# A change to a kernel

A Trainium2 kernel in raw Bass. Each change is traced through the code before it is run; then its result is given, and at the end why.

## The inputs

From the reference program:

~~~python
kernel_name = 'mk_xattn_ffn_d2_seqx_r8_e7f5ba'
~~~

The reference program's inputs, by name, type and shape:

~~~text
x: float32 [16, 128, 256]
ctx_2048: float32 [16, 128, 256]
mask_Bx1x2048_fk1: float32 [16, 1, 256]
L0_xattn_ssm_kernel: float32 [16, 256]
L0_xattn_D: float32 [16]
L0_ffn_gate_w: float32 [1024, 256]
L0_ffn_gate_b: float32 [1024]
L0_ffn_val_w: float32 [1024, 256]
L0_ffn_val_b: float32 [1024]
L0_ffn_out_w: float32 [256, 1024]
L0_ffn_out_b: float32 [256]
L1_xattn_Wq: float32 [128, 128]
L1_xattn_bq: float32 [128]
L1_xattn_Wk: float32 [128, 128]
L1_xattn_bk: float32 [128]
L1_xattn_Wv: float32 [128, 128]
L1_xattn_bv: float32 [128]
L1_ffn_Wc: float32 [512, 256]
L1_ffn_temperature: float32 []
L1_ffn_genes: float32 [512, 32]
L1_ffn_Wd: float32 [256, 32]
L1_ffn_Wu: float32 [256, 32]
L1_ffn_norm_w: float32 [256]
L1_ffn_scale: float32 []
~~~

## The kernel

This version passes the check below. Parts that the changes do not touch are left out, as marked.

~~~python
from contextlib import ExitStack
import concourse.bass as bass
from concourse import mybir
F32 = mybir.dt.float32
BF16 = mybir.dt.bfloat16
U32 = mybir.dt.uint32
ALU = mybir.AluOpType
ACT = mybir.ActivationFunctionType
AX = mybir.AxisListType
P = 128
MAGIC = 12582912.0
LN_EPS = 1e-5
# ... lines 13 to 26 left out
def build(nc, a, out):
    B, C, L = a["x"].shape
    H, HD = a["ssm"].shape[0], C // a["ssm"].shape[0]
    HID = a["gate_w"].shape[0]
    G, GD = a["genes"].shape
    KL, KH, KG = L // P, HID // P, G // P
# ... lines 33 to 43 left out
    assert C == P and L == 2 * P and HD == 8 and K_ALL <= HALF and KG * GD == P
# ... lines 45 to 50 left out
    with ExitStack() as ctx:
# ... lines 52 to 55 left out
        pairs = [ctx.enter_context(nc.psum_tensor(f"pair{i}", [P, 1024], F32)) for i in range(2)]
        banks = [pair[:, 512 * i:512 * (i + 1)] for pair in pairs for i in range(2)]
        banks += [ctx.enter_context(nc.psum_tensor(f"bank{i}", [P, 512], F32)) for i in range(4, 8)]
        ident = sb("ident", [P, P])
        ident16 = sb("ident16", [P, P], BF16)
        half_neg = sb("half_neg", [P, 16])
        wgvT = sb("wgvT", [P, KL, 2 * HID], BF16)
        woT = sb("woT", [P, KH, L], BF16)
        wqkvT = sb("wqkvT", [P, 3, P])
        wcT = sb("wcT", [P, KL, G])
        wduT = sb("wduT", [P, 2 * L])
        genes = sb("genes", [P, KG, GD])
# ... lines 68 to 72 left out
        ones16 = sb("ones16", [P, P], BF16)
# ... lines 74 to 84 left out
        wdu_raw = sb("wdu_raw", [P, 2, 2, KG, GD])
# ... lines 86 to 127 left out
        def ring(n, tile, shape, dt=F32):
            return [inside(tile, shape, dt) for _ in range(n)]
# ... lines 130 to 138 left out
        den32 = [sb(f"den32_{k}", [P, 32]) for k in range(2)]
        x1 = ring(2, "ctx_all", [P, L])
        x1b = ring(2, "ctx_all", [P, L])
        xq = ring(2, "ctx_all", [P, L])
        xqT = inside("ctx_all", [P, KL, P], BF16)
        s6T = inside("ctx_all", [P, P], BF16)
        xn2 = inside("ctx_all", [P, L])
        hqT = inside("ctx_all", [P, KH, P], BF16)
        x2 = inside("ctx_all", [P, 6, L])
        selectors = inside("ctx_all", [P, 2, 4 * HD])
        tanh_g = inside("w_raw", [P, 512])
        val = ring(2, "w_raw", [P, 512])
        hid = inside("w_raw", [P, HID])
        QS = ring(3, "w_raw", [P, GRP, L], BF16)
        ctx_b += ring(NC - 2, "w_raw", [P, L])
        qk = inside("w_int0", [P, 2, L])
        qk_rest = inside("w_int0", [P, 2, L])
        qk_parts = [inside(f"w_int{k + 1}", [P, 3, 2, L], BF16) for k in range(2)]
        neg_max = inside("w_int1", [P, KL, H])
        nm_rest = inside("w_int1", [P, KL, H])
        nm_parts = inside("w_int1", [P, KL, 2, 3, GRP], BF16)
        nm_rows = inside("w_int2", [P, L], BF16)[0:6 * GRP, :]
        exprT = inside("w_int2", [P, P])
        probs = ring(4, "cT", [P, 2, L * KL])
        o_quad = [inside("qT", [P, 4, L]), kv_pair[:].rearrange("p k r j i -> p (k r j i)").rearrange("p (q l) -> p q l", l=L)]
        o_nat = ring(2, "qT", [P, L])
        o_den = ring(2, "qT", [P, L])
        x3 = ring(3, "qT", [P, L])
        xr = ring(3, "qT", [P, L])
        xrT = inside("qT", [P, KL, P])
        down = inside("qT", [P, L])
        logits = ring(2, "toep", [P, G])
        left = inside("toep", [P, G])
        e_all = inside("toep", [P, G])
        e_left = inside("toep", [P, G])
        w_top = inside("toep", [P, G])
        wT = inside("toep", [P, KG, P])
        dx = inside("toep", [P, L])
        dxu = inside("toep", [P, L])
        res = [sb(f"res{k}", [P, L]) for k in range(2)]
        best = sb("best", [P, TOPK])
        best_e = sb("best_e", [P, TOPK])
        made = {}
        def s(name):
            if name not in made:
                made[name] = ctx.enter_context(nc.semaphore(name))
            return made[name]
        (MEAN1, VAR1, RSTD1, NM1, MEAN2, VAR2, RSTD2, NM2, MEAN3, VAR3, RSTD3, NM3, QX, SX, SG, KAPPA, QH, RH, SH, SO,
         NB, WS, RS, R0) = range(24)
        def col(b, n, m=1):
            return st[:, b % 2, n:n + m]
        bank16 = [b[:].bitcast(BF16) for b in banks]
        M, SC, O, X5, X6, X7 = pairs[0], pairs[1], banks[4], banks[5], banks[6], banks[7]
        tops = [slice(HALF * j, HALF * j + K_MAX) for j in range(2)]
        stacks = [slice(HALF * j, HALF * j + K_ALL) for j in range(2)]
        turn5, turn6, turn7, turn_o = {}, {}, {}, {}
        LAST = B - 1
# ... lines 196 to 201 stand in the diff
        @block.tensor
        def _(pe):
            pe.wait_ge(s("ident_ready"), 1)
            pe.sem_inc(s("ident_ready"), -1)
            def sequence(n):
                kind, at = SEQUENCES[n]
                if kind == "x":
                    pe.wait_ge(s("xn_ready"), at + 1)
                    batches = [x_all[:, 2 * at + b, :] for b in range(2)]
                else:
                    pe.wait_ge(s("mirrored"), at + 1)
                    batches = [res[b][:] for b in range(2)]
                if n >= 2:
                    pe.wait_ge(s(f"seq_T{n % 2}_taken"), n // 2)
                for b in range(2):
                    for sh in range(KL):
                        to = (KL * b + sh) * P
                        mm = pe.transpose(banks[6 + n % 2][:, to:to + P], batches[b][:, sh * P:(sh + 1) * P], ident[:])
                mm.then_inc(s(f"seq_T{n % 2}_ready"), 1)
            def convolve(u):
                q, h = u // H, u % H
                pe.wait_ge(s("kv_ready"), u + 1)
                if u >= 2:
                    pe.wait_ge(s("conv_free"), u - 1)
                rhs = kv[u % 2].rearrange("p (s b) j i -> p s (b j i)", b=QB)
                bank, n = banks[2 + u % 2], QB * HD * HD
                for lh in range(KL):
                    for sh in range(lh + 1):
                        mm = pe.matmul(bank[:, lh * n:(lh + 1) * n], toep[:, h, (lh - sh) * P:(lh - sh + 1) * P],
                                       rhs[:, sh, :], start=(sh == 0), stop=(sh == lh))
                mm.then_inc(s("conv_ready"), 1)
            def later_convolve(m, j):
                u = H + PER * m + j
                if m >= 0 and u < UNITS:
                    convolve(u)
            def weights_T(n):
                pe.wait_ge(s("w_int_ready"), n + 1)
                for half in range(2):
                    if n:
                        pe.wait_ge(s("w_T_taken"), 2 * n + half - 1)
                    for m in range(8):
                        if n < 2:
                            at = (4 * half + m % 4) * L + (m // 4) * P
                        else:
                            at = (m % 2) * HID + (4 * half + m // 2) * P
                        mm = pe.transpose(bank16[half][:, m * P:(m + 1) * P], w_int[n][:, at:at + P], ident16[:])
                    mm.then_inc(s("w_T_ready"), 1)
            def in_weights(m, n):
                if m == 0:
                    weights_T(n)
            def out_weights(m):
                if m == 0:
                    weights_T(2)
            def projection_weights(m):
                if m != 0:
                    return
                pe.wait_ge(s("small_ready"), 1)
                pe.wait_ge(s("w_T_taken"), 6)
                for n in range(3):
                    pe.transpose(banks[0][:, n * P:(n + 1) * P], small_raw[:, n, :], ident[:])
                pe.wait_ge(s("mask_rows_in"), 16)
                for k in range(KL):
                    pe.transpose(banks[0][:, 3 * P + k * B:3 * P + (k + 1) * B], mask_rows[:, k * P:(k + 1) * P], ident[0:B, 0:B])
                for n in range(2):
                    for k in range(2):
                        mm = pe.transpose(banks[1][:, (2 * n + k) * P:(2 * n + k + 1) * P],
                                          wdu_raw[:, n, k].rearrange("p r g -> p (r g)"), ident[:])
                mm.then_inc(s("w_T_ready"), 1)
            def choice_weights(m):
                if m != 0:
                    return
                pe.wait_ge(s("w_T_taken"), 7)
                for dk in range(KL):
                    for k in range(KG):
                        mm = pe.transpose(banks[dk][:, k * P:(k + 1) * P], wc_raw[:, k, dk * P:(dk + 1) * P], ident[:])
                mm.then_inc(s("w_T_ready"), 1)
            for n in range(4):
                sequence(n)
            for u in range(H):
                if u in TOEP_AT:
                    pe.wait_ge(s(f"toep{TOEP_AT.index(u)}_in"), 16)
                convolve(u)
                if u == GAMMA_AT:
                    pe.wait_ge(s("ones_ready"), 1)
                    pe.wait_ge(s("abs_sum_ready"), 1)
                    pe.matmul(X5[:, 0:3], ones[:], abs_sum[:], start=True, stop=True).then_inc(s("gamma_sum_ready"), 1)
                if 2 <= u < 2 + len(SEQUENCES) - 4:
                    sequence(u + 2)
            def take5(*user):
                if turn5:
                    pe.wait_ge(s("x5_free"), len(turn5))
# ... lines 293 to 298 stand in the diff
                else:
                    pe.wait_ge(s("seq_T0_taken"), B // 2)
                turn6[user] = len(turn6) + 1
            def take7(*user):
                if turn7:
                    pe.wait_ge(s("x7_free"), len(turn7))
                else:
                    pe.wait_ge(s("seq_T1_taken"), B // 2)
                turn7[user] = len(turn7) + 1
            def take_o(*user):
                if turn_o:
                    pe.wait_ge(s("o_free"), len(turn_o))
                turn_o[user] = len(turn_o) + 1
            def transpose_y(b):
                if not live(b):
                    return
                pe.wait_ge(s("terms_summed"), H * (b // QB + 1))
                take7("y", b)
                for sh in range(KL):
                    mm = pe.transpose(X7[:, sh * P:(sh + 1) * P], yT[:, b // QB, sh, b % QB, :], ident[:])
                mm.then_inc(s("y_T_ready"), 1)
            def transpose_xq(b):
                if not live(b):
                    return
                pe.wait_ge(s("xq_ready"), b + 1)
                pe.wait_ge(s("s6_ready"), b + 1)
                take5("xq", b)
                for n in range(KL):
                    pe.transpose(X5[:, n * P:(n + 1) * P], xq[b % 2][:, n * P:(n + 1) * P], ident[:])
                pe.transpose(bank16[5][:, 2 * L:2 * L + P], s6[b % 2][:], ident16[:]).then_inc(s("xqT_filled"), 1)
            def ffn_in(bank, at):
                for k in range(KL):
                    pe.matmul(bank[:], xqT[:, k, :], wgvT[:, k, at:at + 512], start=(k == 0), stop=False)
                return pe.matmul(bank[:], s6T, b6[:, at:at + 512], start=False, stop=True)
            def gate(b, half):
                if not live(b):
                    return
                if b == 0 and half == 0:
                    pe.wait_ge(s("b6_loaded"), 16 * (2 * NT + 3))
                    pe.wait_ge(s("w_T_taken"), 4)
                take5("gate", b, half)
                ffn_in(X5, 512 * half).then_inc(s("gate_ready"), 1)
            def value(b, half):
                if not live(b):
                    return
                take6("value", b, half)
                ffn_in(X6, HID + 512 * half).then_inc(s("value_ready"), 1)
            def transpose_hidden(b):
                if not live(b):
                    return
                take5("hid", b)
                take6("hid", b)
                for half, bank in enumerate((X5, X6)):
                    pe.wait_ge(s("hq_ready"), 2 * b + half + 1)
                    for m in range(4):
                        n = 4 * half + m
                        mm = pe.transpose(bank[:, m * P:(m + 1) * P], hid[:, n * P:(n + 1) * P], ident[:])
                    mm.then_inc(s("hidT_filled"), 1)
            def ffn_product(b):
# ... lines 358 to 361 left out
                take5("ffn", b)
                for k in range(KH):
                    if k == KH // 2:
                        pe.wait_ge(s("x6_free"), turn6["hid", b])
                    mm = pe.matmul(X5[:, 0:L], hqT[:, k, :], woT[:, k, :], start=(k == 0), stop=(k == KH - 1))
# ... lines 367 to 377 left out
            def project_v(b):
# ... lines 379 to 384 left out
                take7("v", b)
                pe.matmul(X7[:, 0:KL * C], ones16[:], bv3[:].unsqueeze(1).broadcast_to([P, KL, C]), start=True, stop=False)
                for sh in range(KL):
                    cols = slice(sh * P, (sh + 1) * P)
                    mm = pe.matmul(X7[:, cols], ctx_b[b % NC][:, cols], wqkvT[:, 2, :], start=False, stop=(sh == KL - 1))
                mm.then_inc(s("v_bank_ready"), 1)
            def maxima(b, g):
                if not live(b):
                    return
                if b == 0 and g == 0:
                    pe.wait_ge(s("w_T_taken"), 8)
                if g == 0:
                    pe.wait_ge(s(f"qs{b % 3}_loaded"), 16 * 8 * (b // 3 + 1))
                if b or g:
                    pe.wait_ge(s("max_free"), GRP * b + g)
                for th in range(KL):
                    for j in range(2):
                        rows, at = tops[j], 2 * L * j + th * L
                        mm = pe.matmul(M[:, at:at + L], QS[b % 3][rows, g, th * P:(th + 1) * P], KS[b % 3][rows, g, :],
                                       start=True, stop=True)
                mm.then_inc(s("max_ready"), 1)
            def scores(b, g):
                if not live(b):
                    return
                if b == 0 and g == 0:
                    pe.wait_ge(s("conv_free"), UNITS)
                if g == 0:
                    pe.wait_ge(s(f"max_rows{b % 2}_loaded"), 32 * (b // 2 + 1))
                if b == LAST:
                    pe.wait_ge(s("max_free"), GRP * B)
                if b or g:
                    pe.wait_ge(s("scores_free"), GRP * b + (max(g - 1, 0) if b == LAST else g))
                for sh in range(KL):
                    for j in range(2):
                        rows, at = stacks[j], 2 * L * j + sh * L
                        mm = pe.matmul(score_bank(b, g)[:, at:at + L], KS[b % 3][rows, g, sh * P:(sh + 1) * P], QS[b % 3][rows, g, :],
                                       start=True, stop=True)
                mm.then_inc(s("scores_ready"), 1)
            def values(b, q):
                if not live(b):
                    return
                if q == 0:
                    pe.wait_ge(s("x7_free"), turn7["v", b])
                pe.wait_ge(s("scores_free"), GRP * b + 2 * q + 2)
                take_o("values", b, q)
                for sh in range(KL):
                    for jj in range(4):
                        mm = pe.matmul(O[32 * jj:32 * jj + 32, 0:L], v_aug[b % 2][:, sh, 4 * q + jj, :],
                                       probs[(2 * q + jj // 2) % 4][:, jj % 2, sh * L:(sh + 1) * L], start=(sh == 0), stop=(sh == 1))
                mm.then_inc(s("o_ready"), 1)
            def gather_attention(b, q):
                if b != LAST:
                    return
                if q == 0:
                    take6("attention", b)
                    pe.wait_ge(s("selectors_ready"), 2)
                pe.wait_ge(s("o_free"), turn_o["values", b, q])
                to = slice(32 * q, 32 * q + 32)
                pe.matmul(X6[to, L:2 * L], selectors[:, 1], o_quad[b % 2][:, q, :],
                          start=True, stop=True)
                pe.matmul(X6[to, 0:L], selectors[:, 0], o_quad[b % 2][:, q, :], start=True, stop=True
                          ).then_inc(s("attention_gathered"), 1)
# ... lines 447 to 456 stand in the diff
                pe.wait_ge(s("nm_parts_ready"), b + 1)
                take_o("maxima", b)
                for th in range(KL):
                    at = th * P
                    mm = pe.transpose(bank16[4][0:6 * GRP, at:at + P],
                                      nm_parts[:, th].rearrange("p j n g -> p (j n g)"), ident16[:])
                mm.then_inc(s("nm_T_ready"), 1)
            def transpose_xr(b):
# ... lines 465 to 503 stand in the diff
            for m in range(18):
                maxima(m - 7, 0)
                transpose_maxima(m - 8)
                gate(m - 2, 0)
                logits_product(m - 10)
                maxima(m - 7, 1)
                value(m - 2, 0)
                later_convolve(m - 2, 0)
                transpose_y(m)
                later_convolve(m - 2, 1)
                in_weights(m, 0)
                in_weights(m, 1)
                gate(m - 2, 1)
                scores(m - 8, 0)
                later_convolve(m - 2, 2)
                out_weights(m - 1)
                value(m - 2, 1)
                maxima(m - 7, 2)
                transpose_weights(m - 11)
                scores(m - 8, 1)
                later_convolve(m - 2, 3)
                project_qk(m - 5)
                projection_weights(m - 1)
                maxima(m - 7, 3)
                scores(m - 8, 2)
                transpose_xq(m - 1)
                later_convolve(m - 2, 4)
                values(m - 8, 0)
                scores(m - 8, 3)
                maxima(m - 7, 4)
                expressed(m - 11)
                scores(m - 8, 4)
                values(m - 8, 1)
                later_convolve(m - 2, 5)
                maxima(m - 7, 5)
                scores(m - 8, 5)
                down_up(m - 11)
                ffn_product(m - 3)
                scores(m - 8, 6)
                maxima(m - 7, 6)
                choice_weights(m - 2)
                later_convolve(m - 2, 6)
                values(m - 8, 2)
                scores(m - 8, 7)
                maxima(m - 7, 7)
                later_convolve(m - 2, 7)
                transpose_hidden(m - 2)
                transpose_xr(m - 9)
                values(m - 8, 3)
                project_v(m - 6)
            for m in range(18, B + 11):
                gate(m - 2, 0)
                maxima(m - 7, 0)
                transpose_maxima(m - 8)
                logits_product(m - 10)
                maxima(m - 7, 1)
# ... lines 560 to 574 left out
                expressed(m - 11)
# ... lines 576 to 580 left out
                down_up(m - 11)
# ... lines 582 to 597 left out
        def _(sp):
# ... lines 599 to 646 left out
            sp.dma_start(genes[:], a["genes"].rearrange("(k p) c -> p k c", p=P)).then_inc(s("genes_in"), 16)
# ... lines 648 to 677 left out
            def load_x(b):
                if not live(b):
                    return
                if b >= 2:
                    sp.wait_ge(s("x7_free"), turn7["y", b - 2])
# ... lines 683 to 739 left out
            def write_attention(b):
                if not live(b) or b == LAST:
# ... lines 742 to 749 left out
            def load_attention(b):
                if not live(b) or b == LAST:
# ... lines 752 to 761 left out
            def write_inverses(b):
                if not live(b) or b == LAST:
# ... lines 764 to 767 left out
            def spread_inverses(b):
                if not live(b) or b == LAST:
# ... lines 770 to 806 left out
        def _(pool):
            pool.memset(ident[:], 0.0)
# ... lines 809 to 812 left out
            for m in (ident, ident16):
# ... lines 814 to 838 left out
            def clear_operands():
# ... lines 840 to 843 left out
                pool.memset(ones16[:], 1.0)
# ... lines 845 to 930 left out
            def add_output_bias(b):
                if not live(b):
                    return
                pool.wait_ge(s("x7_free"), turn7["y", b])
                if b >= 2:
                    pool.wait_ge(s("x5_free"), turn5["ffn", b - 2])
# ... lines 937 to 961 left out
            def gate_times_value(b, half):
# ... lines 963 to 965 left out
                pool.wait_ge(s("x5_free"), turn5["gate", b, half])
# ... lines 967 to 998 left out
            def make_selectors(b):
                if b != LAST:
                    return
                by_head = ident[:].rearrange("p (j e) -> p j e", e=32)
# ... lines 1003 to 1005 left out
            def add_attention(b):
                if not live(b) or b == LAST:
# ... lines 1008 to 1013 left out
            def normalise_x3(b):
# ... lines 1015 to 1017 left out
                normalise(b, x3[b % 3], xr[b % 3], MEAN3, RSTD3, 1.0 + RMS_EPS, RMS_EPS * LN_EPS, 3, "xr_ready")
            def chosen_weights(b):
                if not live(b) or b == LAST:
# ... lines 1021 to 1024 left out
                pool.tensor_tensor(w_top, e_all, e_left, ALU.subtract).then_inc(s("w_ready"), 1)
            def down_times_xr(b):
                if not live(b) or b == LAST:
                    return
                pool.wait_ge(s("down_ready"), b + 1)
                if b >= 1:
                    pool.wait_ge(s("x7_free"), turn7["down_up", b - 1])
                pool.tensor_tensor(dx, down, xr[b % 3], ALU.mult).then_inc(s("dx_ready"), 1)
            def final_sum(b):
                if not live(b) or b == LAST:
                    return
                pool.wait_ge(s("x7_free"), turn7["down_up", b])
# ... lines 1037 to 1081 left out
        def _(act):
            def copy_query(n):
                i = SEQUENCES.index(("x", n))
                act.wait_ge(s(f"seq_T{i % 2}_ready"), i // 2 + 1)
                act.activation(qT[:, n // 2, :, 2 * n % QB:2 * n % QB + 2, :].rearrange("p s b c -> p b s c"),
                               banks[6 + i % 2][:].rearrange("p (b s c) -> p b s c", b=2, c=C), ACT.Copy
# ... lines 1088 to 1091 left out
            def mirror_context(n):
# ... lines 1093 to 1096 left out
                for b in range(2):
                    mm = act.activation(res[b][:].rearrange("p (k l) -> p k l", l=P),
                                        ctx_all[:, 2 * n + b, :].rearrange("p (k l) -> p k l", l=P)[:, :, ::-1], ACT.Copy)
# ... lines 1100 to 1123 left out
            def round_weights(n):
                act.activation(w_raw[:, n, :], w_raw[:, n, :], ACT.Copy, scale=inv_gammas[:, n:n + 1], bias=MAGIC)
# ... lines 1126 to 1128 left out
            def copy_weights(n):
                for half in range(2):
                    act.wait_ge(s("w_T_ready"), 2 * n + half + 1)
                    src = bank16[half][:, :].rearrange("p (k c) -> p k c", c=P)
                    if n < 2:
                        for dk in range(KL):
                            dst = wgvT[:, dk, HID * n + 512 * half:HID * n + 512 * (half + 1)]
                            mm = act.activation(dst.rearrange("p (k c) -> p k c", c=P), src[:, 4 * dk:4 * dk + 4, :], ACT.Copy)
                    else:
                        dst = woT[:, 4 * half:4 * half + 4, :].rearrange("p k (o c) -> p (k o) c", c=P)
                        mm = act.activation(dst, src, ACT.Copy)
# ... lines 1140 to 1143 left out
            def copy_projection_weights(m):
# ... lines 1145 to 1147 left out
                act.activation(wqkvT[:, 0, :], banks[0][:, 0:P], ACT.Copy, scale=QK_SCALE)
                act.activation(wqkvT[:, 1:3, :].rearrange("p n c -> p (n c)"), banks[0][:, P:3 * P], ACT.Copy)
                act.activation(mask_cols[:].rearrange("p k b -> p (k b)"), banks[0][:, 3 * P:3 * P + KL * B], ACT.Copy)
                act.wait_ge(s("clear_act"), 1)
                act.activation(wduT[:], banks[1][:], ACT.Copy).then_inc(s("w_T_taken"), 1)
            def copy_choice_weights(m):
# ... lines 1154 to 1156 left out
                for dk in range(KL):
                    mm = act.activation(wcT[:, dk, :], banks[dk][:], ACT.Copy, scale=norm_cols[:, dk:dk + 1])
# ... lines 1159 to 1174 left out
            def copy_xqT(b):
# ... lines 1176 to 1178 left out
                act.activation(xqT.rearrange("p k t -> p (k t)"), X5[:, 0:L], ACT.Copy, bias=-MAGIC)
                act.activation(s6T, bank16[5][:, 2 * L:2 * L + P], ACT.Copy).then_inc(s("x5_free"), 1)
            def tanh_gate(b, half):
                if not live(b):
                    return
                act.wait_ge(s("gate_ready"), 2 * b + half + 1)
                act.activation(tanh_g, X5[:], ACT.Tanh, scale=col(b, SG)).then_inc(s("tanh_ready"), 1)
            def copy_value(b, half):
                if not live(b):
                    return
                act.wait_ge(s("value_ready"), 2 * b + half + 1)
                if b >= 1:
                    act.wait_ge(s("hid_ready"), 2 * b + half - 1)
                act.activation(val[half], X6[:], ACT.Copy).then_inc(s("x6_free"), 1)
            def quantise_hidden(b):
                if not live(b):
                    return
                act.wait_ge(s("sh_ready"), b + 1)
                for half in range(2):
                    cols = slice(512 * half, 512 * (half + 1))
                    act.activation(hid[:, cols], hid[:, cols], ACT.Copy, scale=col(b, SH), bias=MAGIC
                                   ).then_inc(s("hq_ready"), 1)
            def copy_hidden_T(b, half):
                if not live(b):
                    return
                bank, free = ((X5, "x5_free"), (X6, "x6_free"))[half]
                act.wait_ge(s("hidT_filled"), 2 * b + half + 1)
                act.activation(hqT[:, 4 * half:4 * half + 4, :].rearrange("p k t -> p (k t)"), bank[:], ACT.Copy,
                               bias=-MAGIC).then_inc(s(free), 1)
            def value_operand(b):
                if not live(b):
                    return
                act.wait_ge(s("v_bank_ready"), b + 1)
                if b >= 2:
                    act.wait_ge(s("o_ready"), 4 * (b - 1))
                for k in range(KL):
                    mm = act.activation(v_aug[b % 2][:, k, :, 0:HD], X7[:, k * C:(k + 1) * C].rearrange("p (h d) -> p h d", d=HD),
                                        ACT.Copy, scale=mask_cols[:, k, b:b + 1])
                mm.then_inc(s("x7_free"), 1)
            def copy_max_rows(b):
                if not live(b):
                    return
                act.wait_ge(s("nm_T_ready"), b + 1)
                if b >= 1:
                    act.wait_ge(s(f"max_rows{(b - 1) % 2}_loaded"), 32 * ((b - 1) // 2 + 1))
                act.activation(nm_rows, bank16[4][0:6 * GRP, 0:L], ACT.Copy).then_inc(s("o_free"), 1)
            def exps(b, g):
                if not live(b):
                    return
                done = 4 * b + g // 2 - 1
                act.wait_ge(s("scores_ready"), GRP * b + g + 1)
                if g % 2 == 0 and done >= 1:
                    act.wait_ge(s("o_ready"), done)
                act.activation(probs[g % 4].rearrange("p j l -> p (j l)"), score_bank(b, g)[:], ACT.Exp).then_inc(s("scores_free"), 1)
            def collect(b, q):
                if not live(b):
                    return
                act.wait_ge(s("o_ready"), 4 * b + q + 1)
                if q == 0 and b >= 2:
                    act.wait_ge(s(f"o{b % 2}_written"), 64 * (b // 2))
                act.activation(o_quad[b % 2][:, q, :], O[:, 0:L], ACT.Copy).then_inc(s("o_free"), 1)
            def copy_xrT(b):
# ... lines 1241 to 1254 stand in the diff
                act.wait_ge(s("nb_ready"), b + 1)
                if b >= 1:
                    act.wait_ge(s("w_ready"), b)
                act.activation(e_all, logits[b % 2], ACT.Exp, bias=col(b, NB), scale=temp_scale[:, 0:1])
            def exp_left(b):
                if not live(b):
                    return
                if b == LAST:
                    act.wait_ge(s("best_found"), 4 * (b + 1))
                else:
                    act.wait_ge(s("best_struck"), 4 * (b + 1))
                    act.activation(e_left, left, ACT.Exp, bias=col(b, NB), scale=temp_scale[:, 0:1])
                act.activation(best_e[:], best[:], ACT.Exp, bias=col(b, NB), scale=temp_scale[:, 0:1],
                               accum_out=col(b, WS)).then_inc(s("exs_ready"), 1)
            def copy_wT(b):
# ... lines 1270 to 1281 stand in the diff
                act.wait_ge(s("down_up_filled"), b + 1)
                act.wait_ge(s("rs_ready"), b + 1)
                if b >= 1:
                    act.wait_ge(s("dx_ready"), b)
                act.activation(down, X7[:, 0:L], ACT.Tanh, scale=col(b, RS)).then_inc(s("down_ready"), 1)
            for m in range(18):
                copy_xqT(m - 3)
                exps(m - 10, 3)
                collect(m - 10, 0)
                copy_projection_weights(m - 4)
                exps(m - 10, 4)
                copy_exprT(m - 13)
                collect(m - 10, 1)
                exps(m - 10, 5)
                quantise_hidden(m - 4)
                tanh_down(m - 13)
                exps(m - 10, 6)
                collect(m - 10, 2)
                exps(m - 10, 7)
                exp_logits(m - 12)
                copy_xrT(m - 11)
                copy_hidden_T(m - 4, 0)
                collect(m - 10, 3)
                copy_hidden_T(m - 4, 1)
                value_operand(m - 8)
                copy_max_rows(m - 9)
                tanh_gate(m - 3, 0)
                exp_left(m - 12)
                copy_logits(m - 11)
                copy_value(m - 3, 0)
                tanh_gate(m - 3, 1)
                exps(m - 9, 0)
                copy_value(m - 3, 1)
                copy_out_weights(m)
                exps(m - 9, 1)
                copy_wT(m - 12)
                copy_choice_weights(m - 4)
                exps(m - 9, 2)
            for m in range(18, B + 13):
                exps(m - 10, 3)
                collect(m - 10, 0)
                exps(m - 10, 4)
                copy_exprT(m - 13)
                collect(m - 10, 1)
                copy_xqT(m - 3)
                exps(m - 10, 5)
                tanh_down(m - 13)
                exps(m - 10, 6)
                quantise_hidden(m - 4)
                exps(m - 10, 7)
                collect(m - 10, 2)
                exp_logits(m - 12)
                copy_xrT(m - 11)
                collect(m - 10, 3)
                copy_hidden_T(m - 4, 0)
                copy_hidden_T(m - 4, 1)
                value_operand(m - 8)
# ... lines 1339 to 1350 left out
        def _(dve):
# ... lines 1352 to 1405 left out
            for u in range(H):
# ... lines 1407 to 1412 left out
                if u == GAMMA_AT:
                    dve.wait_ge(s("gamma_sum_ready"), 1)
                    dve.tensor_scalar(gammas[:], X5[:, 0:3], 1.0 / (HID * L), 1e-5, ALU.mult, ALU.max)
# ... lines 1416 to 1437 left out
            def first_sum(b):
# ... lines 1439 to 1445 left out
                dve.tensor_tensor(x1[b % 2], X7[:, 0:L], x_b[b % 2][:], ALU.add).then_inc(s("x7_free"), 1)
            def gather_x1(b):
                if not live(b):
                    return
                dve.wait_ge(s("x7_free"), turn7["y", b])
# ... lines 1451 to 1474 left out
            def open_gate(b, half):
# ... lines 1476 to 1480 left out
                dve.scalar_tensor_tensor(hid[:, 512 * half:512 * (half + 1)], tanh_g, 1.0, X5[:], ALU.add, ALU.mult
                                         ).then_inc(s("x5_free"), 1)
# ... lines 1483 to 1505 left out
            def second_sum(b):
# ... lines 1507 to 1513 left out
                dve.scalar_tensor_tensor(x2[:, b % 6, :], X5[:, 0:L], col(b, SO), x1b[b % 2], ALU.mult, ALU.add
                                         ).then_inc(s("x5_free"), 1)
            def gather_x2(b):
                if not live(b):
                    return
                dve.wait_ge(s("x5_free"), turn5["ffn", b])
# ... lines 1520 to 1538 left out
                    return
                if g == 0 and b >= 1:
                    dve.wait_ge(s("nm_parts_ready"), b)
                dve.wait_ge(s("max_ready"), GRP * b + g + 1)
                dve.tensor_reduce(neg_max[:, :, 2 * g:2 * g + 2].rearrange("p t j -> p j t"),
                                  M[:].rearrange("p (j t s) -> p j t s", t=KL, s=L), AX.X, ALU.max, negate=True
                                  ).then_inc(s("max_free"), 1)
            def inverse_denominators(b):
                if not live(b) or b == LAST:
                    return
                k = b % 2
                dve.wait_ge(s(f"den{k}_loaded"), 16 * (b // 2 + 1))
                dve.reciprocal(den32[k][:], den32[k][:]).then_inc(s("den_inverted"), 1)
            def mask_denominators(b):
                if not live(b) or b == LAST:
                    return
                k = b % 2
                if b == 0:
                    dve.wait_ge(s("mask32_in"), 16 * H)
                dve.wait_ge(s("den_inverted"), b + 1)
                dve.tensor_tensor(den32[k][:], den32[k][:], mask32_all[:, b, :], ALU.mult).then_inc(s("den_ready"), 1)
            def attention_masked(b):
                if b != LAST:
                    return
                k = b % 2
                dve.wait_ge(s("attention_gathered"), 4)
                dve.wait_ge(s("x3_ready"), b - 1)
                dve.tensor_tensor(o_nat[k], X6[:, 0:L], mask_b[b % NC][:], ALU.mult).then_inc(s("attention_scaled"), 1)
            def attention_inverses(b):
                if b != LAST:
                    return
                dve.wait_ge(s("attention_gathered"), 4)
                dve.wait_ge(s("x3_ready"), b - 1)
                dve.reciprocal(o_den[b % 2], X6[:, L:2 * L]).then_inc(s("attention_scaled"), 1)
            def attention_scaled(b):
                if b != LAST:
                    return
                k = b % 2
                dve.wait_ge(s("attention_scaled"), B - 1 + 2)
                dve.tensor_tensor(o_nat[k], o_nat[k], o_den[k], ALU.mult).then_inc(s("attention_scaled"), 1)
            def attention_added(b):
                if b != LAST:
                    return
                dve.wait_ge(s("attention_scaled"), B - 1 + 3)
                dve.wait_ge(s("res_ready"), b - 2)
                dve.tensor_tensor(x3[b % 3], x2[:, b % 6, :], o_nat[b % 2], ALU.add).then_inc(s("x3_ready"), 1)
            def gather_x3(b):
                if not live(b):
                    return
                dve.wait_ge(s("x3_ready"), b + 1)
                gather(b, 2, x3[b % 3], "var3_ready")
            def moments_x3(b):
                if not live(b):
                    return
                if b >= 2:
                    dve.wait_ge(s("xr_ready"), b - 1)
                moments_of(b, 2, MEAN3, "var3_ready")
# ... lines 1596 to 1602 stand in the diff
            def top_bias(b):
                if not live(b):
                    return
                dve.wait_ge(s("best_found"), 4 * b + 1)
                dve.tensor_scalar(col(b, NB), best[:, 0:1], temp_scale[:, 0:1], -1.0, ALU.mult, ALU.mult).then_inc(
                    s("nb_ready"), 1)
            def top_strike(b, r):
                if not live(b):
                    return
                dve.wait_ge(s("best_found"), 4 * b + r + 1)
                dve.match_replace(left, best[:, 8 * r:8 * r + 8], logits[b % 2] if r == 0 else left, GONE
                                  ).then_inc(s("best_struck"), 1)
            def top_next(b, r):
                if not live(b):
                    return
                dve.wait_ge(s("best_struck"), 4 * b + r)
                dve.max(best[:, 8 * r:8 * r + 8], left).then_inc(s("best_found"), 1)
            def inverse_weight_sum(b):
                if not live(b):
                    return
                dve.wait_ge(s("exs_ready"), b + 1)
                dve.reciprocal(col(b, RS), col(b, WS)).then_inc(s("rs_ready"), 1)
            def choose_last(b):
                if b != LAST:
                    return
                dve.wait_ge(s("exs_ready"), b + 1)
                dve.wait_ge(s("best_struck"), 4 * (b + 1))
                dve.wait_ge(s("wT_filled"), b)
                dve.scalar_tensor_tensor(w_top, left, GONE, e_all, ALU.is_le, ALU.mult).then_inc(s("w_ready"), 1)
            def up_times_xr(b):
                if b != LAST:
                    return
                dve.wait_ge(s("rs_ready"), b + 1)
                dve.wait_ge(s("down_up_filled"), b + 2)
                dve.wait_ge(s("res_ready"), b)
                dve.scalar_tensor_tensor(dxu, X5[:, 0:L], col(b, RS), xr[b % 3], ALU.mult, ALU.mult).then_inc(
                    s("x5_free"), 1)
            def times_down(b):
                if b != LAST:
                    return
                dve.wait_ge(s("down_ready"), b + 1)
                dve.wait_ge(s("x5_free"), turn5["up", b])
                dve.tensor_tensor(dxu, dxu, down, ALU.mult).then_inc(s("dx_ready"), 1)
            def last_sum(b):
                if b != LAST:
                    return
                dve.wait_ge(s("dx_ready"), b + 1)
                dve.wait_ge(s(f"res{b % 2}_out"), 16 * (b // 2))
                dve.tensor_tensor(res[b % 2][:], dxu, x3[b % 3], ALU.add).then_inc(s("res_ready"), 1)
            def down_times_up(b):
                if not live(b) or b == LAST:
                    return
                dve.wait_ge(s("dx_ready"), b + 1)
                if b >= 1:
                    dve.wait_ge(s("res_ready"), b)
                dve.scalar_tensor_tensor(dxu, X7[:, L:2 * L], col(b, RS), dx, ALU.mult, ALU.mult).then_inc(
                    s("x7_free"), 1)
# ... lines 1660 to 1763 left out
_IN = dict(x="x", ctx_2048="ctx", mask_Bx1x2048_fk1="mask", L0_xattn_ssm_kernel="ssm", L0_xattn_D="d",
# ... lines 1765 to 1767 left out
           L1_ffn_genes="genes", L1_ffn_Wd="wd", L1_ffn_Wu="wu", L1_ffn_norm_w="norm_w", L1_ffn_scale="scale")
# ... lines 1769 to 1787 left out
~~~

## The check

Each version is built for the chip and then run in the instruction-level simulator with its race detector on. The run must end, and the outputs must be finite and agree with the reference within bounds. A version can fail by a data race, a semaphore race, a deadlock, NaN or inf, wrong values, a read of memory that it has not written, or a refusal by the build. The simulator fills memory that was never written with NaN and refuses most reads of bytes that still belong to an earlier tile.

## Change 1, to the kernel above

~~~diff
--- before.py
+++ after.py
@@ -196,6 +196,10 @@
         sc_banks = (SC, M)
         def live(b):
             return 0 <= b < B
+        def end_bank(b):
+            return X5 if b == LAST else X7
+        def end_free(b):
+            return "x5_free" if b == LAST else "x7_free"
         def score_bank(b, g):
             return sc_banks[g % 2] if b == LAST else SC
         block = ctx.enter_context(nc.Block())
@@ -293,6 +297,11 @@
                 else:
                     pe.wait_ge(s("gammas_ready"), 1)
                 turn5[user] = len(turn5) + 1
+            def take_end(user, b):
+                if b == LAST:
+                    take5(user, b)
+                else:
+                    take7(user, b)
             def take6(*user):
                 if turn6:
                     pe.wait_ge(s("x6_free"), len(turn6))
@@ -447,10 +456,8 @@
             def keep_busy(b, k):
                 if b != LAST:
                     return
-                if k == 0:
-                    pe.wait_ge(s("x5_free"), turn5["ffn", b])
-                for _ in range((22, 34)[k]):
-                    pe.matmul(X5[:], ones16[:], wgvT[:, 0, 0:512], start=True, stop=True)
+                for _ in range((20, 22)[k]):
+                    pe.matmul(O[:], ones16[:], wgvT[:, 0, 0:512], start=True, stop=True)
             def transpose_maxima(b):
                 if not live(b):
                     return
@@ -465,39 +472,40 @@
                 if not live(b):
                     return
                 pe.wait_ge(s("xr_ready"), b + 1)
-                take7("xr", b)
+                take_end("xr", b)
                 for n in range(KL):
-                    mm = pe.transpose(X7[:, n * P:(n + 1) * P], xr[b % 3][:, n * P:(n + 1) * P], ident[:])
+                    mm = pe.transpose(end_bank(b)[:, n * P:(n + 1) * P], xr[b % 3][:, n * P:(n + 1) * P], ident[:])
                 mm.then_inc(s("xrT_filled"), 1)
             def logits_product(b):
                 if not live(b):
                     return
-                take7("logits", b)
+                take_end("logits", b)
                 for k in range(KL):
-                    mm = pe.matmul(X7[:], xrT[:, k, :], wcT[:, k, :], start=(k == 0), stop=(k == KL - 1))
+                    mm = pe.matmul(end_bank(b)[:], xrT[:, k, :], wcT[:, k, :], start=(k == 0), stop=(k == KL - 1))
                 mm.then_inc(s("logits_filled"), 1)
             def transpose_weights(b):
                 if not live(b):
                     return
                 pe.wait_ge(s("w_ready"), b + 1)
-                take7("weights", b)
+                take_end("weights", b)
                 for k in range(KG):
-                    mm = pe.transpose(X7[:, k * P:(k + 1) * P], w_top[:, k * P:(k + 1) * P], ident[:])
+                    mm = pe.transpose(end_bank(b)[:, k * P:(k + 1) * P], w_top[:, k * P:(k + 1) * P], ident[:])
                 mm.then_inc(s("wT_filled"), 1)
             def expressed(b):
                 if not live(b):
                     return
-                take7("expressed", b)
+                take_end("expressed", b)
                 for k in range(KG):
-                    mm = pe.matmul(X7[GD * k:GD * (k + 1), 0:P], genes[:, k, :], wT[:, k, :], start=True, stop=True)
+                    mm = pe.matmul(end_bank(b)[GD * k:GD * (k + 1), 0:P], genes[:, k, :], wT[:, k, :], start=True, stop=True)
                 mm.then_inc(s("expr_filled"), 1)
             def down_up(b):
                 if not live(b):
                     return
-                take7("down_up", b)
                 if b != LAST:
+                    take7("down_up", b)
                     pe.matmul(X7[:], exprT, wduT[:], start=True, stop=True).then_inc(s("down_up_filled"), 1)
                     return
+                take7("down", b)
                 pe.matmul(X7[:, 0:L], exprT, wduT[:, 0:L], start=True, stop=True).then_inc(s("down_up_filled"), 1)
                 take5("up", b)
                 pe.matmul(X5[:, 0:L], exprT, wduT[:, L:2 * L], start=True, stop=True).then_inc(s("down_up_filled"), 1)
@@ -1241,14 +1249,14 @@
                 if not live(b):
                     return
                 act.wait_ge(s("xrT_filled"), b + 1)
-                act.activation(xrT.rearrange("p k t -> p (k t)"), X7[:, 0:L], ACT.Copy).then_inc(s("x7_free"), 1)
+                act.activation(xrT.rearrange("p k t -> p (k t)"), end_bank(b)[:, 0:L], ACT.Copy).then_inc(s(end_free(b)), 1)
             def copy_logits(b):
                 if not live(b):
                     return
                 act.wait_ge(s("logits_filled"), b + 1)
                 if b >= 2:
                     act.wait_ge(s("best_struck"), 4 * (b - 2) + 1)
-                act.activation(logits[b % 2], X7[:], ACT.Copy).then_inc(s("x7_free"), 1)
+                act.activation(logits[b % 2], end_bank(b)[:], ACT.Copy).then_inc(s(end_free(b)), 1)
             def exp_logits(b):
                 if not live(b):
                     return
@@ -1270,12 +1278,12 @@
                 if not live(b):
                     return
                 act.wait_ge(s("wT_filled"), b + 1)
-                act.activation(wT.rearrange("p k t -> p (k t)"), X7[:], ACT.Copy).then_inc(s("x7_free"), 1)
+                act.activation(wT.rearrange("p k t -> p (k t)"), end_bank(b)[:], ACT.Copy).then_inc(s(end_free(b)), 1)
             def copy_exprT(b):
                 if not live(b):
                     return
                 act.wait_ge(s("expr_filled"), b + 1)
-                act.activation(exprT, X7[:, 0:P], ACT.Copy).then_inc(s("x7_free"), 1)
+                act.activation(exprT, end_bank(b)[:, 0:P], ACT.Copy).then_inc(s(end_free(b)), 1)
             def tanh_down(b):
                 if not live(b):
                     return
@@ -1596,7 +1604,7 @@
             def top_first(b):
                 if not live(b):
                     return
-                dve.wait_ge(s("x7_free"), turn7["logits", b])
+                dve.wait_ge(s(end_free(b)), (turn5 if b == LAST else turn7)["logits", b])
                 if b >= 1:
                     dve.wait_ge(s("exs_ready"), b)
                 dve.max(best[:, 0:8], logits[b % 2]).then_inc(s("best_found"), 1)
~~~

### Trace

**Step 1. The hunks in order.**
- After `sc_banks`: adds `end_bank(b)` (X5 = `banks[5]` for LAST, else X7 = `banks[7]`) and `end_free(b)` (`x5_free` or `x7_free`).
- After `take5`: adds `take_end(user, b)`, which records in `turn5` for LAST and in `turn7` otherwise.
- `keep_busy`: the wait on `x5_free` goes, the target changes from X5 to O (`banks[4]`), and the counts become 20 and 22.
- `transpose_xr`, `logits_product`, `transpose_weights`, `expressed`: turn and bank chosen by `take_end` and `end_bank`.
- `down_up`: `take7("down_up", b)` only for b != LAST; LAST uses `take7("down", b)`, then `take5("up", b)`.
- ACT `copy_xrT`, `copy_logits`, `copy_wT`, `copy_exprT`: bank and release follow the same choice.
- DVE `top_first`: waits on `x5_free` against `turn5["logits", b]` for LAST.

**Step 2. Names and keys.** `end_bank` is defined after X5 and X7 and reads `LAST`, a closure name assigned before any call. `take_end("logits", b)` calls `take5(user, b)`, which stores the tuple `("logits", b)`, and `turn5["logits", b]` looks up that tuple. The PE body is printed before the DVE body, so the entry exists when DVE reads it. The key `turn7["down_up", LAST]` no longer exists. The printed readers are `down_times_xr` (reads b-1, and returns for LAST) and `final_sum` (returns for LAST). Neither asks for the missing key.

**Step 3. Does `keep_busy` on O race?** It writes `O[:]` with no `take_o`. O's readers are `collect` and `copy_max_rows` on ACT. `values(LAST, 3)` is the last O user in program order, and `gather_attention(LAST, 3)` has `pe.wait_ge(s("o_free"), turn_o["values", b, q])`, which is met only after `collect(LAST, 3)`. A `keep_busy` behind that wait is ordered. The call sites are in left-out lines, so this place stays open, neither closed nor a finding. The operands `ones16` and `wgvT` are the same ones as before, and 512 fp32 columns fill one bank.

**Step 4. X5 handover into the chain.** The last X5 user before the end chain is `ffn_product(LAST)`; its release is `second_sum`'s `x5_free` increment. Call its turn T. `take5("xr", LAST)` waits `x5_free >= T`, then records T+1. The new wait covers the DVE read of X5 by `second_sum`, so the transposes cannot collide with it. Dropping `keep_busy` from X5 also removes an untracked writer there.

**Step 5. The chain by numbers on LAST.**
- xr: turn T+1, written to X5, released by `copy_xrT(LAST)`, which makes `x5_free` T+1.
- logits: `take5` waits T+1, so `xrT` is written before the matmul reads it. Turn T+2, released by `copy_logits`.
- `top_first(LAST)` waits `x5_free >= T+2`, so `logits` is complete before `max`.
- weights: waits T+2 and `w_ready`; turn T+3, released by `copy_wT`.
- expressed: waits T+3, so `wT` is written before its matmuls. Turn T+4, released by `copy_exprT(LAST)`.

Each wait does two jobs: it frees the bank and it proves that the SBUF copy has landed. Each turn has one increment, and only one turn is outstanding, so no other increment can meet a wait early.

**Step 6. A middle batch.** For b = LAST-1, `take_end` is `take7`, the bank is X7 and the release is `x7_free`. `expressed` takes turn7 number E, `copy_exprT` releases E, and `take7("down_up", b)` waits for at least E. `exprT` is therefore ordered before the `down_up` matmul. Nothing alters here.

**Step 7. `down_up(LAST)`: what orders its read of `exprT`?** The lines are:

`take7("down", b)`
`pe.matmul(X7[:, 0:L], exprT, wduT[:, 0:L], start=True, stop=True)`
`take5("up", b)`

The writer is `act.activation(exprT, end_bank(b)[:, 0:P], ACT.Copy).then_inc(s(end_free(b)), 1)`. For LAST this increments `x5_free`, to T+4. The wait in `take7("down", b)` is on `x7_free >= len(turn7)`. None of the four end users of LAST is in `turn7` any more; the newest entry there is that of an earlier batch, `("down_up", LAST-1)`, released by `down_times_up(LAST-1)` on DVE. That release says nothing about `copy_exprT(LAST)`. The wait that does cover it, `x5_free >= T+4`, is inside `take5("up", b)`, one line after the matmul that reads `exprT`.

**Step 8. Can another wait stand in?** The PE queue reaches `expressed(LAST)` at m = B+10, then five left-out lines, then `down_up(LAST)`. The calls of the first loop show the other PE helpers: at m = B+10, `maxima(m - 7, ..)`, `scores(m - 8, ..)`, `values(m - 8, ..)` and `gate(m - 2, ..)` all have batches beyond LAST and return. `keep_busy` now contains no wait at all. PE program order does not help, since the writer is ACT. ACT itself waits `expr_filled >= LAST+1`, incremented on completion of the `expressed` matmul, so its copy cannot even begin before that. The Trainium skill's architecture page says that engines run in parallel and synchronise only through semaphores. PE may thus read `exprT` while ACT writes it, or before.

**Step 9. Could `x7_free` be held late enough by chance?** `down_times_up(LAST-1)` depends on `dx_ready` and `res_ready` of earlier batches. Meanwhile LAST must pass through top-k, the exps, `choose_last`, `transpose_weights` and `expressed`. Even if it were late, no semaphore edge would link it to `copy_exprT(LAST)`. The pair stays unordered on every schedule: ACT write and PE read of the same [P, P] bytes inside `w_int2`. Without a detector the matmul would probably use batch LAST-1's `exprT`, giving wrong values for one batch.

**Step 10. The rest of the tail.** The up matmul on X5 waits T+4, so it is properly ordered. `up_times_xr` waits `down_up_filled >= b+2`, the two increments of LAST. `tanh_down` waits `down_up_filled >= b+1`, met by the down matmul. `times_down` waits `turn5["up", b]`, T+5, which `up_times_xr` increments. No cycle shows here. The reverse hazard, `copy_exprT(LAST)` overwriting `exprT` under `down_up(LAST-1)`, is closed by `expr_filled`, since matmuls complete in program order.

**Step 11. Weighing.** The certain fault is the unordered read of `exprT` by the first matmul of `down_up(LAST)`: the change moved the release to `x5_free` but left the wait on `x7_free`. The placement of `keep_busy` is at most a possible second race of the same kind. Wrong values would follow only if the race went unreported. The forecast is a data race on `exprT`.

Verdict before the run: it fails with a data race (chance of passing: 4 in 100).

### Result

The version failed with a data race.

~~~text
RaceCondition: Single-core race (core 0)
WRITE(w_int2) without proper synchronization with prior op READ(w_int2) which is PE instruction #2756, but this WRITE is only synchronized with PE instructions through #2755.
Prior Instruction I-3898 :  PE Matmult wait:S[x7_free]>=107 out=[dt.float32@bank7_set:[[512, 128], [1, 256]]] in=[dt.float32@wduT_set:[[512, 128], [1, 256]], dt.float32@w_int2_set+896:[[1024, 128], [1, 128]]] start_tensor_calc=True stop_tensor_calc=True tile_size=(128, 128) tile_position=(0, 0)  update:S[down_up_filled]++1
Current Instruction I-7429 : ACT Activation wait:S[expr_filled]>=16 out=[dt.float32@w_int2_set+896:[[1024, 128], [1, 128]]] in=[dt.float32@bank5_set:[[512, 128], [1, 128]], 0, 1, 0] func=ActivationFunctionType.Copy  update:S[x5_free]++1
~~~

## Trying a fix

Step 7 found this: the prior read, PE #2756 (`x7_free`>=107), is the down matmul; the later write, I-7429 (`expr_filled`>=16), is `copy_exprT(LAST)`, synchronised only through #2755. The down matmul needs the `x5_free` wait of `take5("up", b)`, so that call goes first.

~~~diff
--- before.py
+++ after.py
@@ -506,7 +506,7 @@
                     pe.matmul(X7[:], exprT, wduT[:], start=True, stop=True).then_inc(s("down_up_filled"), 1)
                     return
+                take5("up", b)
                 take7("down", b)
                 pe.matmul(X7[:, 0:L], exprT, wduT[:, 0:L], start=True, stop=True).then_inc(s("down_up_filled"), 1)
-                take5("up", b)
                 pe.matmul(X5[:, 0:L], exprT, wduT[:, L:2 * L], start=True, stop=True).then_inc(s("down_up_filled"), 1)
             for m in range(18):
~~~

`x5_free` at T+4 includes `copy_exprT(LAST)`, so both matmuls now read `exprT` after its write. Turn numbers and increments stay the same. No cycle arises: that copy needs only `expressed(LAST)`, issued earlier, and the `x7_free` wait moves later. The remaining risk is the unprinted call sites of `keep_busy`, which writes O without a turn; the message names no such conflict, so passing is likely. Chance of passing: 88 in 100.

The patched version passed the check.

The run confirms that the reported pair is now ordered and shows no other fault; the patched version was not run on a chip. The patch cures the fault: `x5_free` at T+4 is exactly the count that includes the copy's own release. It adds no wait, only moves one before the down matmul, and gives up no part of the change. The unprinted call sites of `keep_busy` raised no report.

## Why change 1 failed

The deciding rule is the architecture page's: engines run in parallel and synchronise only through semaphores. In the passing kernel `("expressed", b)` was itself an X7 turn, so `take7("down_up", b)` waited for the copy's own increment and protected the read. A chip would be harmed too, since the matmul could take stale or half-written `exprT` (not run).

The trace in hindsight. Steps 7 and 8 decided it, and they hold. The simulator took the read first, so the report came from the write's side.

Step 8 judged five left-out lines by the calls of the first loop. The consecutive PE numbers in the message leave no room for another PE matmul or transpose there, if the first of them is the last matmul of `expressed(LAST)`, which is likely. Step 3 rested on left-out call sites of `keep_busy`; the patched version keeps that code unchanged and passes, so the checker sees no second race on O. Step 9's stale values are not run.

To carry over. When a copy's release moves to another semaphore with its PSUM bank, check each consumer of the copied SBUF tile: a bank-turn wait on the old semaphore may have been its only proof that the copy had landed.
